# A change to a kernel

A Trainium2 kernel in raw Bass. Each change is traced through the code before it is run; then its result is given, and at the end why.

## The inputs

The reference program's inputs, by name, type and shape:

~~~text
x: float32 [1250, 1024]
src: int32 [20000]
dst: int32 [20000]
edge_type_8: int32 [20000]
L0_gnn_rms_w: float32 [1024]
L0_gnn_W_down: float32 [1024, 256]
L0_gnn_Wl: float32 [256, 256]
L0_gnn_Wr: float32 [256, 256]
L0_gnn_att: float32 [4, 64]
L0_gnn_W_up: float32 [256, 1024]
L1_gnn_W: float32 [1024, 1024]
L1_gnn_a: float32 [1, 2048]
L2_gnn_weight: float32 [8, 1024, 1024]
L2_gnn_root: float32 [1024, 1024]
L2_gnn_bias: float32 [1024]
L2_gnn_w_gate: float32 [2048, 1024]
L2_gnn_b_gate: float32 [1024]
L3_gnn_W: float32 [1024, 1024]
L3_gnn_b: float32 [1024]
~~~

## The kernel

This version passes the check below. Parts that the changes do not touch are left out, as marked.

~~~python
import concourse.bass as bass
from concourse import mybir
from contextlib import ExitStack
F32 = mybir.dt.float32
F32R = mybir.dt.float32r
F16 = mybir.dt.float16
I32 = mybir.dt.int32
ALU = mybir.AluOpType
ACT = mybir.ActivationFunctionType
AX = mybir.AxisListType
P = 128
N = 1250
D = 1024
E = 20000
NT = -(-N // P)
NP = NT * P
TAIL = N - (NT - 1) * P
KD = D // P
HALF = 512
R = 8
# ... lines 21 to 24 left out
SB = 32
NS = NP // SB
CA = EC + NT
CH2 = CA // 2
WG = -(-NS // 3)
LQ = -(-((E + NP + NS * (P - 1)) // P) // 4)
LS = 4 * LQ
CW = NP // 4
# ... lines 33 to 35 left out
AL = 320
PUTS_A1 = 72
BF16 = mybir.dt.bfloat16
QT = 4
QE = QT * P
# ... lines 41 to 46 stand in the diff
class Phase(ExitStack):
    def __init__(self, nc):
        super().__init__()
        self.nc, self.sems = nc, []
        self.callback(self.clear)
    def sem(self, name):
        self.sems.append(self.nc.alloc_semaphore(name))
        return self.sems[-1]
# ... lines 55 to 57 left out
class Count:
    def __init__(self, sem):
        self.sem, self.n = sem, 0
# ... lines 61 to 64 left out
class LayerNormRelu:
    def __init__(self, ctx, nc, tag, ps, deep=2, bufs=None):
        def sem(name):
            return ctx.sem(f"{tag}_{name}")
        def sb(name, shape, dt):
            return ctx.enter_context(nc.sbuf_tensor(f"{tag}_{name}", shape, dt))
        self.nc, self.ps, self.deep = nc, ps, deep
        self.h, self.hi, self.lo = bufs if bufs is not None else (
            sb("h", [P, 2, D], F32), sb("hi", [P, 2, KD, P], F32R), sb("lo", [P, 2, KD, P], F32R))
# ... lines 74 to 76 left out
        self.lo_ready = sem("lo_ready")
        self.used = sem("used")
        self.h_read = sem("h_read")
    def turn(self, pe, ident, b):
        pe.wait_ge(self.h_ready, b + 1)
        for half in range(2):
            if b >= self.deep:
                pe.wait_ge(self.lo_ready, 2 * (b - self.deep) + half + 1)
# ... lines 85 to 88 left out
    def part_hi(self, act, b):
        for half in range(2):
            act.wait_ge(self.turned, 2 * b + half + 1)
            if b >= 2 and half == 0:
                act.wait_ge(self.used, b - 1)
            self.nc.scalar.activation(self.hi[:, b % 2, 4 * half:4 * half + 4, :].rearrange("p k n -> p (k n)"),
                                      self.ps[2 * (b % self.deep) + half][:, :], ACT.Copy).then_inc(self.hi_ready, 1)
    def part_lo(self, dve, b):
        for half in range(2):
            dve.wait_ge(self.hi_ready, 2 * b + half + 1)
            self.nc.vector.tensor_tensor(self.lo[:, b % 2, 4 * half:4 * half + 4, :].rearrange("p k n -> p (k n)"),
                                         self.ps[2 * (b % self.deep) + half][:, :],
                                         self.hi[:, b % 2, 4 * half:4 * half + 4, :].rearrange("p k n -> p (k n)").bitcast(F32),
                                         ALU.subtract).then_inc(self.lo_ready, 1)
    def product(self, pe, b, w_hi, w_lo, banks, width=D, w_ready=None, between=None):
# ... lines 104 to 118 left out
class Norm:
    def __init__(self, nc, sb):
        self.nc = nc
        self.parts, self.mv = sb("parts", [P, NT, 2, 6]), sb("mv", [P, NT, 2])
        self.var, self.std = sb("var", [P, NT]), sb("std", [P, NT])
        self.rstd, self.shift = sb("rstd", [P, NT]), sb("shift", [P, NT])
    def begin(self, ctx, tag):
        self.s_var, self.s_std = ctx.sem(tag + "_var"), ctx.sem(tag + "_std")
        self.s_rstd, self.s_ready = ctx.sem(tag + "_rstd"), ctx.sem(tag + "_norm_ready")
# ... lines 128 to 138 left out
    def part_var(self, cols):
        self.nc.vector.tensor_scalar_add(self.var[:, cols], self.mv[:, cols, 1], LN_EPS).then_inc(self.s_var, 1)
    def part_vector(self, dve, cols, i):
        dve.wait_ge(self.s_std, i + 1)
        self.nc.vector.reciprocal(self.rstd[:, cols], self.std[:, cols]).then_inc(self.s_rstd, 1)
        dve.wait_ge(self.s_rstd, i + 1)
        self.nc.vector.scalar_tensor_tensor(out=self.shift[:, cols], in0=self.mv[:, cols, 0], scalar=-1.0, in1=self.rstd[:, cols],
                                            op0=ALU.mult, op1=ALU.mult).then_inc(self.s_ready, 1)
    def part_scalar(self, act, cols, i):
        act.wait_ge(self.s_var, i + 1)
        self.nc.scalar.activation(self.std[:, cols], self.var[:, cols], ACT.Sqrt).then_inc(self.s_std, 1)
    def scalar(self, act):
        act.wait_ge(self.s_var, 1)
        self.nc.scalar.activation(self.std[:, :], self.var[:, :], ACT.Sqrt).then_inc(self.s_std, 1)
        act.wait_ge(self.s_ready, 1)
def act_h(nc, act, ln, X, s, b):
    if b >= 2:
        act.wait_ge(ln.turned, 2 * (b - 2) + 2)
    nc.scalar.activation(ln.h[:, b % 2, :], X[:, b, :], ACT.Relu, bias=s.shift[:, b:b + 1],
                         scale=s.rstd[:, b:b + 1]).then_inc(ln.h_ready, 1)
class Weights:
    def __init__(self, ctx, nc, tag, dram, width=D, slots=4, stage=None):
        def sem(name):
            return ctx.sem(f"{tag}_{name}")
        self.nc, self.dram, self.slots = nc, dram, slots
        self.stage = ctx.enter_context(nc.sbuf_tensor(f"{tag}_stage", [P, slots, width], F32)) if stage is None else stage
        self.hi = ctx.enter_context(nc.sbuf_tensor(f"{tag}_hi", [P, KD, width], F32R))
        self.lo = ctx.enter_context(nc.sbuf_tensor(f"{tag}_lo", [P, KD, width], F32R))
        self.loaded = [sem(f"loaded{i}") for i in range(slots)]
        self.hi_out = sem("hi_out")
        self.lo_out = sem("lo_out")
    def load(self, sp, ks=range(KD)):
        for k in ks:
            if k >= self.slots:
                sp.wait_ge(self.lo_out, k - self.slots + 1)
            sp.dma_start(self.stage[:, k % self.slots, :], self.dram[k * P:(k + 1) * P, :]).then_inc(self.loaded[k % self.slots], 16)
    def part_hi(self, act, k):
        act.wait_ge(self.loaded[k % self.slots], 16 * (k // self.slots + 1))
        self.nc.scalar.activation(self.hi[:, k, :], self.stage[:, k % self.slots, :], ACT.Copy).then_inc(self.hi_out, 1)
    def part_lo(self, dve, k):
        dve.wait_ge(self.hi_out, k + 1)
        self.nc.vector.tensor_tensor(self.lo[:, k, :], self.stage[:, k % self.slots, :], self.hi[:, k, :].bitcast(F32),
                                     ALU.subtract).then_inc(self.lo_out, 1)
def row_broadcast(dram_row, width):
    return dram_row.rearrange("(a n) -> a n", a=1).to_broadcast([P, width])
def nodes_phase(nc, a, t, cst, X, ps, keep, st):
    with Phase(nc) as ctx:
        def sb(name, shape, dt=F32):
            return ctx.enter_context(nc.sbuf_tensor("e_" + name, shape, dt))
        def sem(name):
            return ctx.sem("e_" + name)
        ident, tri, along16 = cst["ident"], cst["tri"], cst["along16"]
        ln = LayerNormRelu(ctx, nc, "n0", ps, deep=1)
# ... lines 192 to 209 left out
        prod, acc = sb("prod", [P, 3 * CA]), sb("acc", [P, 3 * CA])
# ... lines 211 to 213 left out
        many, tiles, tiles16 = sb("many", [P, 1]), sb("tiles", [P, 1]), sb("tiles16", [P, 1], F16)
        base16, first = sb("base16", [P, NS], F16), sb("first", [P, 1])
# ... lines 216 to 220 left out
        RING = 6
# ... lines 222 to 233 left out
        s_w, s_edges, s_rms = sem("w_in"), sem("edges_in"), sem("rms_in")
# ... lines 235 to 240 left out
        s_tab = [sem(f"tab{i}") for i in range(XB)]
        s_chain = sem("v_chain")
# ... lines 243 to 247 left out
        s_spot, s_put, s_listed, s_ones = sem("spots_ready"), sem("puts_ready"), sem("listed"), sem("ones_set")
# ... lines 249 to 251 left out
        GROUPS = [range(g, min(g + 4, CA)) for g in range(0, CA, 4)]
# ... lines 253 to 371 left out
                nc.vector.tensor_scalar(keep["last"][:, :], ps[1][:, 65:65 + NS], -1.0, None, ALU.add)
# ... lines 373 to 629 left out
def softmax_phase(nc, a, t, cst, ps, keep):
    with Phase(nc) as ctx:
        def sb(name, shape, dt=F32):
            return ctx.enter_context(nc.sbuf_tensor("m_" + name, shape, dt))
        def sem(name):
            return ctx.sem("m_" + name)
# ... lines 636 to 638 left out
        NG, NX, NO, EARLY = 8, 4, 4, 16
# ... lines 640 to 653 left out
        s_chain = sem("v_chain")
# ... lines 655 to 710 left out
        def _(dve):
            chain = Count(s_chain)
# ... lines 713 to 722 left out
                nc.vector.tensor_tensor(oh[:, t0:t1, :], cst["along16"][:, 0:SB].unsqueeze(1).to_broadcast([P, t1 - t0, SB]),
                                        keep["dls16"][:, t0:t1].unsqueeze(2).to_broadcast([P, t1 - t0, SB]), ALU.is_equal).then_inc(s_oh, 1)
# ... lines 725 to 753 left out
            dve.wait_ge(s_eo, LQ)
            for c in range(HD):
                nc.vector.tensor_tensor_scan(hist[:, :, c], f[:, :], hist[:, :, c], 0.0, ALU.mult, ALU.add).then_inc(s_scan, 1)
            dve.wait_ge(s_scan, HD)
        @block.tensor
        def _(pe):
            def one_hots(n):
                pe.wait_ge(s_oh, 1 if 4 * n + 3 < EARLY else 2)
                if n >= 1:
                    pe.wait_ge(s_oht, n)
                for i in range(4):
                    last_ = nc.tensor.matmul(rep[i * SB:(i + 1) * SB, i * P:(i + 1) * P], oh[:, 4 * n + i, :], ident16[:, :], start=True, stop=True)
                last_.then_inc(s_rep, 1)
# ... lines 767 to 780 left out
            for i in range(LQ + 2):
# ... lines 782 to 803 left out
                if i < LQ:
                    pe.wait_ge(s_lg, i + 1)
                    if i >= 2:
                        pe.wait_ge(s_exp, i - 1)
# ... lines 808 to 814 stand in the diff
        def sem(name):
            return ctx.sem("u_" + name)
        ident, along16 = cst["ident"], cst["along16"]
        lsrc, bqs, dls, last, hist = keep["lsrc"], keep["bqs"], keep["dls"], keep["last"], keep["hist"]
        NR = 3
        tab = sb("tab", [P, NS, HD])
        den = sb("den", [P, NS])
        comb = sb("comb", [P, 2, H, P], F32R)
# ... lines 823 to 829 stand in the diff
        s_w, s_whi, s_wlo, s_tab, s_tab_g = sem("wu_in"), sem("wu_hi_out"), sem("wu_lo_out"), sem("tab_in"), sem("tab_in_g")
        s_norm, s_aT, s_hi, s_lo, s_up, s_xadd = sem("agg_normed"), sem("agg_turned"), sem("agg_hi"), sem("agg_lo"), sem("up_done"), sem("x_added")
        s_one, s_cmm, s_cout = sem("one_hots"), sem("counted"), sem("counts_copied")
        s_out = [sem(f"pairs_out{r}") for r in range(NR)]
# ... lines 834 to 854 stand in the diff
            for s in range(MINE, NS):
                n = nc.gpsimd.value_load(last[0:1, s:s + 1], min_val=0, max_val=LS - 1)
                pool.dma_start(tab[:, s, :], hist[:, bass.ds(n, 1), :].rearrange("p n d -> p (n d)")).then_inc(s_tab_g, 16)
        @block.scalar
# ... lines 859 to 865 stand in the diff
                    act.wait_ge(s_cmm, 4 * m + x + 1)
                    nc.scalar.activation(pairs[:, m % NR, x, :], ps[4 + x][:, 0:CW], ACT.Copy).then_inc(s_cout, 1)
                if m == FIRST - 4:
                    act.wait_ge(s_w, 32)
                    nc.scalar.activation(wu_hi[:, :, :], wu[:, :, :], ACT.Copy).then_inc(s_whi, 1)
                b = step_at(m)
                if 0 <= b < NT:
                    act.wait_ge(s_aT, b + 1)
# ... lines 874 to 879 stand in the diff
            def link(ins):
                chain.up(ins)
                dve.wait_ge(s_chain, chain.n)
            def one_hots(m):
                if m >= NR:
                    dve.wait_ge(s_cmm, 4 * (m - NR + 1))
# ... lines 886 to 893 stand in the diff
                    last_ = nc.vector.tensor_tensor(X[:, b, n * HALF:(n + 1) * HALF], X[:, b, n * HALF:(n + 1) * HALF], ps[2 + n][:, :], ALU.add)
                last_.then_inc(s_xadd, 1)
                dve.wait_ge(s_xadd, b + 1)
                st.tile(X, b, link)
            link(nc.vector.tensor_copy(srcf[:, :], lsrc[:, :]))
            link(nc.vector.tensor_scalar(quarter[:, :], srcf[:, :], float(CW), None, ALU.is_ge))
# ... lines 900 to 908 stand in the diff
                    nc.vector.tensor_copy(rowf[:, 0:1], row_i[:, :])
                    link(nc.vector.tensor_copy(lastf[:, :], last[:, :]))
                    link(nc.vector.tensor_scalar(rowf[:, 1:2], rowf[:, 0:1], float(LS // 2), None, ALU.add))
# ... lines 912 to 914 left out
                    nc.vector.tensor_copy(keep["sel"][:, :, 0], upto[:, :, 0])
                    link(nc.vector.tensor_tensor(keep["sel"][:, :, 1:NS], upto[:, :, 1:NS], upto[:, :, 0:NS - 1], ALU.subtract))
                if m == FIRST - 3:
                    dve.wait_ge(s_tab, 16 * MINE)
                    dve.wait_ge(s_tab_g, 16 * (NS - MINE))
                    link(nc.vector.tensor_scalar(den[:, :], tab[:, :, DH], 1e-16, None, ALU.add))
                    link(nc.vector.reciprocal(den[:, :], den[:, :]))
                    for g in range(NT // 2):
                        cut = slice(8 * g, 8 * g + 8)
                        nc.vector.tensor_tensor(tab[:, cut, 0:DH], tab[:, cut, 0:DH], den[:, cut].unsqueeze(2).to_broadcast([P, 8, DH]), ALU.mult).then_inc(s_norm, 1)
                    dve.wait_ge(s_whi, 1)
                    nc.vector.tensor_tensor(wu_lo[0:DH, :, :], wu[0:DH, :, :], wu_hi[0:DH, :, :].bitcast(F32), ALU.subtract).then_inc(s_wlo, 1)
                k = step_at(m)
                if 0 <= k - 1 < NT:
                    b = k - 1
                    dve.wait_ge(s_hi, b + 1)
                    nc.vector.tensor_tensor(comb[DH:P, b % 2, :, :].rearrange("p h (s d) -> p h s d", d=SB), ps[b % 2][DH:P, :].rearrange("p (s h d) -> p h s d", h=H, d=SB),
# ... lines 932 to 937 stand in the diff
                pe.wait_ge(s_norm, b // 2 + 1)
                if b >= 2:
                    pe.wait_ge(s_lo, b - 1)
# ... lines 941 to 944 left out
            def up(b):
                if b == 0:
                    pe.wait_ge(s_wlo, 1)
# ... lines 948 to 950 left out
                for h in range(H):
                    for n in range(2):
                        nc.tensor.matmul(ps[2 + n][:, :], comb[:, b % 2, h, :], wu_hi[:, h, n * HALF:(n + 1) * HALF], start=(h == 0), stop=False)
# ... lines 954 to 962 stand in the diff
                k = step_at(m)
                if 0 <= k < NT:
# ... lines 965 to 1125 stand in the diff
                                in_=keep["rec"][0:EP, c, :], in_offset=None).then_inc(done, 16)
    pool.wait_ge(done, 16 * len(columns))
def neighbour_phase(nc, a, t, cst, X, ps, st, h1, al, ar, dinv, keep):
    with Phase(nc) as ctx:
        def sb(name, shape, dt=F32):
            return ctx.enter_context(nc.sbuf_tensor("q_" + name, shape, dt))
        def sem(name):
            return ctx.sem("q_" + name)
# ... lines 1134 to 1149 left out
        s_off, s_whole, s_deg, s_root = sem("self_off"), sem("counts_copied"), sem("deg_done"), sem("deg_root")
        s_row, s_rowout = sem("al_turned"), sem("al_row_out")
        s_chain, s_u, s_ex, s_pr = sem("v_chain"), sem("u_ready"), sem("ex_ready"), sem("p_ready")
        s_phi, s_plo, s_hhi, s_hlo = sem("p_hi_out"), sem("p_lo_out"), sem("h1_hi_out"), sem("h1_lo_out")
        s_agg, s_neg, s_en, s_x, s_out = sem("agg_done"), sem("neg_ready"), sem("exp_ready"), sem("x_ready"), sem("x_out")
        s_bank, s_listed = sem("banks_read"), sem("listed")
        block = ctx.enter_context(nc.Block())
        @block.sync
        def _(sp):
            def counts_in(b):
                cols = t["counts"].rearrange("(k p) n -> p k n", p=P)[:, :, b * P:(b + 1) * P]
                sp.dma_start(p[:, b % CB, :, :], cols).then_inc(s_p[b % CB], 16)
            for b in range(CB):
                counts_in(b)
            for b in range(NT):
# ... lines 1165 to 1167 left out
                if b >= 2:
                    sp.wait_ge(s_x, b - 1)
                    sp.dma_start(t["x2"][(b - 2) * P:(b - 1) * P, :], X[:, b - 2, :]).then_inc(s_out, 16)
            for b in range(NT - 2, NT):
                sp.wait_ge(s_x, b + 1)
                sp.dma_start(t["x2"][b * P:(b + 1) * P, :], X[:, b, :]).then_inc(s_out, 16)
            sp.wait_ge(s_out, 16 * NT)
# ... lines 1175 to 1217 left out
        def _(dve):
            chain = Count(s_chain)
# ... lines 1220 to 1316 left out
def relations_phase(nc, a, t, cst, X, ps, st, keep):
    with Phase(nc) as ctx:
        def sb(name, shape, dt=F32):
            return ctx.enter_context(nc.sbuf_tensor("r_" + name, shape, dt))
        def sem(name):
            return ctx.sem("r_" + name)
        ident, along, bq = cst["ident"], cst["along"], keep["bq"]
# ... lines 1324 to 1327 left out
        WS, YB, GB, CB, HB = 4, 3, 2 * QT, 2, 6
        weight, root, gate = a["L2_gnn_weight"], a["L2_gnn_root"], a["L2_gnn_w_gate"]
# ... lines 1330 to 1334 left out
        FIRST = [R * NT + 3, 2 * R * NT + 3]
# ... lines 1336 to 1339 left out
        stage = sb("stage", [P, WS, HALF])
        w_hi, w_lo = sb("w_hi", [P, KD, HALF], F32R), sb("w_lo", [P, KD, HALF], F32R)
# ... lines 1342 to 1353 left out
        s_w, s_whi, s_wlo, s_wfree = [sem(f"w_in{i}") for i in range(WS)], sem("w_hi_out"), sem("w_lo_out"), sem("w_used")
        s_prod, s_yev, s_dev, s_yout = sem("products"), sem("y_copied"), sem("u_or_z_read"), [sem(f"y_out{i}") for i in range(YB)]
        s_meta, s_split, s_bias, s_u0 = sem("list_in"), sem("list_split"), sem("gate_bias_in"), sem("bias_in")
        s_chain = sem("v_chain")
        s_oh, s_cmm, s_cadd = sem("one_hots"), sem("counted"), sem("counts_added")
# ... lines 1359 to 1435 left out
            def w_part(n):
                act.wait_ge(s_w[n % WS], 16 * (n // WS + 1))
                if n >= KD:
                    act.wait_ge(s_wfree, n - KD + 1)
                nc.scalar.activation(w_hi[:, n % KD, :], stage[:, n % WS, :], ACT.Copy).then_inc(s_whi, 1)
# ... lines 1441 to 1494 left out
            def w_part(n):
                dve.wait_ge(s_whi, n + 1)
                nc.vector.tensor_tensor(w_lo[:, n % KD, :], stage[:, n % WS, :], w_hi[:, n % KD, :].bitcast(F32), ALU.subtract).then_inc(s_wlo, 1)
            def one_hots(i, u):
                cols = slice(i * QT, (i + 1) * QT)
                nc.vector.tensor_tensor(oht[:, u, :].rearrange("p (t r) -> p t r", r=R), along[:, 0:R].unsqueeze(1).to_broadcast([P, QT, R]),
                                        meta[:, cols, 2].unsqueeze(2).to_broadcast([P, QT, R]), ALU.is_equal)
                return nc.vector.tensor_tensor(oh[:, u, :].rearrange("p (t d) -> p t d", d=P), along[:, :].unsqueeze(1).to_broadcast([P, QT, P]),
                                               dl[:, cols].unsqueeze(2).to_broadcast([P, QT, P]), ALU.is_equal)
            def count(i):
                if i >= CB:
                    dve.wait_ge(s_cmm, i - CB + 1)
                one_hots(i, i % CB).then_inc(s_oh, 1)
# ... lines 1508 to 1671 left out
def tail_phase(nc, a, t, cst, X, x_at, ps, st, dinv, out):
    with Phase(nc) as ctx:
        def sb(name, shape, dt=F32):
            return ctx.enter_context(nc.sbuf_tensor("z_" + name, shape, dt))
        def at_next():
            return -(-nc.sbuf_base // 32) * 32
        def placed(name, shape, dt, offset):
            return nc.alloc_sbuf_tensor_at("z_" + name, shape, dt, offset=offset)
        def sem(name):
            return ctx.sem("z_" + name)
        ident = cst["ident"]
        st.begin(ctx, "l3s")
        stage = sb("stage", [P, 4, D])
        wa_hi, wa_lo = sb("wa_hi", [P, KD, HALF], F32R), sb("wa_lo", [P, KD, HALF], F32R)
        h = sb("h", [P, 2, D])
        hi, lo = sb("hi", [P, 2, KD, P], F32R), sb("lo", [P, 2, KD, P], F32R)
# ... lines 1688 to 1697 left out
        ln = LayerNormRelu(ctx, nc, "l3", ps, bufs=(h, hi, lo))
        arrived = [sem("in0"), sem("in1")]
        s_turn, s_hi, s_lo, s_mm, s_th, s_z, s_x, s_out = (sem(n) for n in (
            "turned", "hi_out", "lo_out", "product_done", "tanh_ready", "z_ready", "x_ready", "x3_out"))
        s_in, s_wturn, s_whi, s_wlo, s_bias = [sem(f"w_in{o}") for o in range(KD)], sem("w_turned"), sem("w_hi_out"), sem("w_lo_out"), sem("bias_in")
# ... lines 1703 to 1705 left out
        s_chain = sem("v_chain")
        EARLY, LATE = slice(0, 8), slice(8, NT)
# ... lines 1708 to 1770 left out
            def w_part(g):
                act.wait_ge(s_wturn, g + 1)
                nc.scalar.activation(group(g)[2], w_bank(g)[:, :].rearrange("p (k n) -> p k n", n=P), ACT.Copy).then_inc(s_whi, 1)
# ... lines 1774 to 1825 left out
            def w_part(g):
                dve.wait_ge(s_whi, g + 1)
                nc.vector.tensor_tensor(group(g)[3], w_bank(g)[:, :].rearrange("p (k n) -> p k n", n=P), group(g)[2].bitcast(F32), ALU.subtract).then_inc(s_wlo, 1)
# ... lines 1829 to 1914 left out
        def _(pe):
# ... lines 1916 to 1976 left out
            for b in range(1, NT):
# ... lines 1978 to 1981 left out
                for k in range(KD):
                    if k % 4 == 0:
                        pe.wait_ge(ln.lo_ready, 2 * b + k // 4 + 1)
                    half_step(b, k, 0)
                    last = half_step(b, k, 1)
                last.then_inc(ln.used, 1)
# ... lines 1988 to 1999 left out
def constants(nc, cst, t):
    with Phase(nc) as ctx:
# ... lines 2002 to 2010 left out
        def _(pool):
            nc.gpsimd.iota(pads[:, :, :], pattern=[[0, LT], [0, REC]], base=0, channel_multiplier=R).then_inc(s_pads, 1)
            nc.gpsimd.memset(cst["ident"][:, :], 0.0).then_inc(s_set, 1)
# ... lines 2014 to 2016 left out
            nc.gpsimd.memset(cst["tri"][:, :], 1.0).then_inc(s_set, 1)
# ... lines 2018 to 2025 left out
        def _(dve):
# ... lines 2027 to 2030 left out
            nc.vector.tensor_copy(cst["along"][:, :], along_i[:, :])
def gnn_kernel(nc, a, out, stop=None):
    t = {"xl": nc.dram_tensor("t_xl", [NP, XL], F32, kind="Internal").ap(),
# ... lines 2034 to 2039 stand in the diff
         "tiles": nc.dram_tensor("t_tiles", [LS, P * CW], F16, kind="Internal").ap()}
    for n in ("x2", "x3", "h2", "zx"):
        t[n] = nc.dram_tensor("t_" + n, [NP, D], F32, kind="Internal").ap()
    with Phase(nc) as ctx:
        def sb(name, shape, dt=F32):
            return ctx.enter_context(nc.sbuf_tensor(name, shape, dt))
        ps = [ctx.enter_context(nc.psum_tensor(f"bank{i}", [P, HALF], F32)) for i in range(8)]
        cst = {"ident": sb("ident", [P, P]), "tri": sb("tri", [P, CA], F16), "ident16": sb("ident16", [P, P], F16), "along": sb("along", [P, P]),
               "ones": sb("ones", [P, 2]), "ones16": sb("ones16", [P, 2], F16)}
        x_at = -(-nc.sbuf_base // 32) * 32
        X = sb("x", [P, NT, D])
        al, ar, dinv = sb("al", [P, NT]), sb("ar", [P, NT]), sb("dinv", [P, NT])
        constants(nc, cst, t)
        st = Norm(nc, sb)
# ... lines 2054 to 2059 stand in the diff
                keep["lsrc"], keep["bqs"] = listed("lsrc", [P, LS], I32), listed("bqs", [P, LS], I32)
                keep["rst"], keep["dls"], keep["att"] = listed("rst", [P, LS]), listed("dls", [P, LS]), listed("att", [P, HID])
                cst["unit"], cst["along16"] = listed("unit", [P, CA], F16), listed("along16", [P, AL], F16)
                keep["dls16"] = listed("dls16", [P, LS], F16)
                keep["oh"], keep["last"] = listed("oh", [P, LS, SB], F16), listed("last", [P, NS], I32)
# ... lines 2065 to 2073 stand in the diff
_INS = ["x", "src", "dst", "edge_type_8", "L0_gnn_rms_w", "L0_gnn_W_down", "L0_gnn_Wl", "L0_gnn_Wr", "L0_gnn_att", "L0_gnn_W_up",
        "L1_gnn_W", "L1_gnn_a", "L2_gnn_weight", "L2_gnn_root", "L2_gnn_bias", "L2_gnn_w_gate", "L2_gnn_b_gate", "L3_gnn_W", "L3_gnn_b"]
def kernel(**inputs):
    import numpy as _np
# ... lines 2078 to 2090 left out
~~~

## The check

Each version is built for the chip and then run in the instruction-level simulator with its race detector on. The run must end, and the outputs must be finite and agree with the reference within bounds. A version can fail by a data race, a semaphore race, a deadlock, NaN or inf, wrong values, a read of memory that it has not written, or a refusal by the build. The simulator fills memory that was never written with NaN and refuses most reads of bytes that still belong to an earlier tile.

## Change 1, to the kernel above

~~~diff
--- before.py
+++ after.py
@@ -41,6 +41,8 @@
 NQ = (E + NT * (QE - 1)) // QE
 LT = NQ * QT
 CC = EC // 2
+PRE = 5
+M1 = 30
 REC = 3
 XB = 4
 LN_EPS = 1e-5
@@ -808,7 +810,7 @@
                     for x in range(4):
                         last_ = nc.tensor.transpose(vb[i % 2][:, x * P:(x + 1) * P], spread[:, i % 2, x, :, :].rearrange("p h d -> p (h d)"), ident[:, :])
                     last_.then_inc(s_v, 1)
-def up_phase(nc, a, t, cst, X, ps, keep, st):
+def up_phase(nc, a, t, cst, X, ps, keep, st, stage_at):
     with Phase(nc) as ctx:
         def sb(name, shape, dt=F32):
             return ctx.enter_context(nc.sbuf_tensor("u_" + name, shape, dt))
@@ -823,7 +825,7 @@
         wu, wu_hi, wu_lo = sb("wu", [P, H, D]), sb("wu_hi", [P, H, D], F32R), sb("wu_lo", [P, H, D], F32R)
         srcf, part = sb("srcf", [P, LS]), sb("part", [P, LS])
         quarter = sb("quarter", [P, LS])
-        col16, row16 = sb("col16", [P, LS], F16), sb("row16", [P, LS], F16)
+        col, row16 = sb("col", [P, LS]), sb("row16", [P, LS], F16)
         one_r, one_c = sb("one_r", [P, NR, 4, P], F16), sb("one_c", [P, NR, 4, CW], F16)
         pairs = sb("pairs", [P, NR, 4, CW], F16)
         lastf, row_i, rowf, upto = sb("lastf", [P, NS]), sb("row_i", [P, 1], I32), sb("rowf", [P, 2]), sb("upto", [P, 2, NS])
@@ -834,21 +836,36 @@
         s_chain, s_iota = sem("v_chain"), sem("iota")
         block = ctx.enter_context(nc.Block())
         FIRST = 16
-        STEPS = [FIRST + 11 * k // 4 for k in range(NT + 3)]
+        STEPS = [FIRST + k for k in range(NT + 3)]
         MINE = 12
-        assert STEPS[-1] < LQ
+        EARLY = slice(0, 8)
+        assert STEPS[-1] < M1
+        stage = nc.alloc_sbuf_tensor_at("u_stage", [P, PRE, D], F32, offset=stage_at)
+        st.begin(ctx, "us")
+        s_cols, s_kept, s_stage = sem("columns_ready"), sem("lists_out"), sem("w_in")
         def step_at(m):
             return STEPS.index(m) if m in STEPS else -1
         @block.sync
         def _(sp):
-            for m in range(LQ):
+            sp.wait_ge(s_cols, 1)
+            sp.dma_start(t["cols"], col[:, :]).then_inc(s_kept, 16)
+            sp.dma_start(t["rows"], row16[:, :]).then_inc(s_kept, 16)
+            sp.dma_start(t["along"], along16[:, :]).then_inc(s_kept, 16)
+            for m in range(M1):
                 if m < MINE:
                     n = nc.sync.value_load(last[0:1, m:m + 1], min_val=0, max_val=LS - 1)
                     sp.dma_start(tab[:, m, :], hist[:, bass.ds(n, 1), :].rearrange("p n d -> p (n d)")).then_inc(s_tab, 16)
                 sp.wait_ge(s_cout, 4 * m + 4)
                 sp.dma_start(t["tiles"][4 * m:4 * m + 4, :].rearrange("x (p c) -> p x c", c=CW), pairs[:, m % NR, :, :]).then_inc(s_out[m % NR], 16)
+                if m == FIRST:
+                    sp.wait_ge(s_tab, 16 * MINE)
+                    sp.wait_ge(s_tab_g, 16 * (NS - MINE))
+                    for k in range(PRE):
+                        sp.dma_start(stage[:, k, :], a["L1_gnn_W"][k * P:(k + 1) * P, :]).then_inc(s_stage, 16)
             for r in range(NR):
-                sp.wait_ge(s_out[r], 16 * len(range(r, LQ, NR)))
+                sp.wait_ge(s_out[r], 16 * len(range(r, M1, NR)))
+            sp.wait_ge(s_kept, 48)
+            sp.wait_ge(s_stage, 16 * PRE)
         @block.gpsimd
         def _(pool):
             nc.gpsimd.iota(row_i[:, :], pattern=[[1, 1]], base=0, channel_multiplier=1).then_inc(s_iota, 1)
@@ -859,7 +876,7 @@
         def _(act):
             for x in range(2):
                 act.dma_start(wu[x * DH:(x + 1) * DH, :, :], a["L0_gnn_W_up"].rearrange("(h j) n -> j h n", j=DH)).then_inc(s_w, 16)
-            for m in range(LQ):
+            for m in range(M1):
                 if m >= NR:
                     act.wait_ge(s_out[m % NR], 16 * (m // NR))
                 for x in range(4):
@@ -874,6 +891,7 @@
                     if b >= 2:
                         act.wait_ge(s_up, b - 1)
                     nc.scalar.activation(comb[:, b % 2, :, :].rearrange("p h (s d) -> p h s d", d=SB), ps[b % 2][:, :].rearrange("p (s h d) -> p h s d", h=H, d=SB), ACT.Copy).then_inc(s_hi, 1)
+            st.part_scalar(act, EARLY, 0)
         @block.vector
         def _(dve):
             chain = Count(s_chain)
@@ -886,8 +904,8 @@
                 cut = slice(4 * m, 4 * m + 4)
                 nc.vector.tensor_tensor(one_r[:, m % NR, :, :], along16[:, 0:P].unsqueeze(1).to_broadcast([P, 4, P]),
                                         row16[:, cut].unsqueeze(2).to_broadcast([P, 4, P]), ALU.is_equal)
-                nc.vector.tensor_tensor(one_c[:, m % NR, :, :], along16[:, 0:CW].unsqueeze(1).to_broadcast([P, 4, CW]),
-                                        col16[:, cut].unsqueeze(2).to_broadcast([P, 4, CW]), ALU.is_equal).then_inc(s_one, 1)
+                for x in range(4):
+                    nc.vector.tensor_scalar(one_c[:, m % NR, x, :], along16[:, 0:CW], col[:, 4 * m + x:4 * m + x + 1], None, ALU.is_equal).then_inc(s_one, 1)
             def up_add(b):
                 dve.wait_ge(s_up, b + 1)
                 for n in range(2):
@@ -900,9 +918,10 @@
             for q in range(2, 4):
                 link(nc.vector.tensor_scalar(part[:, :], srcf[:, :], float(q * CW), None, ALU.is_ge))
                 link(nc.vector.tensor_tensor(quarter[:, :], quarter[:, :], part[:, :], ALU.add))
-            nc.vector.scalar_tensor_tensor(out=col16[:, :], in0=quarter[:, :], scalar=-float(CW), in1=srcf[:, :], op0=ALU.mult, op1=ALU.add)
+            nc.vector.scalar_tensor_tensor(out=col[:, :], in0=quarter[:, :], scalar=-float(CW), in1=srcf[:, :], op0=ALU.mult, op1=ALU.add)
             link(nc.vector.scalar_tensor_tensor(out=row16[:, :], in0=quarter[:, :], scalar=float(SB), in1=dls[:, :], op0=ALU.mult, op1=ALU.add))
-            for m in range(LQ):
+            nc.vector.sem_inc(s_cols, 1)
+            for m in range(M1):
                 one_hots(m)
                 if m == 2:
                     dve.wait_ge(s_iota, 1)
@@ -932,6 +951,9 @@
                                             comb[DH:P, b % 2, :, :].rearrange("p h (s d) -> p h s d", d=SB).bitcast(F32), ALU.subtract).then_inc(s_lo, 1)
                 if 0 <= k - 3 < NT:
                     up_add(k - 3)
+                if k - 3 == EARLY.stop - 1:
+                    st.part_var(EARLY)
+            st.part_vector(dve, EARLY, 0)
         @block.tensor
         def _(pe):
             def turn(b):
@@ -954,9 +976,9 @@
                     for n in range(2):
                         last_ = nc.tensor.matmul(ps[2 + n][:, :], comb[0:DH, b % 2, h, :], wu_lo[0:DH, h, n * HALF:(n + 1) * HALF], start=False, stop=(h == H - 1))
                 last_.then_inc(s_up, 1)
-            for m in range(LQ):
-                pe.wait_ge(s_one, m + 1)
+            for m in range(M1):
                 for x in range(4):
+                    pe.wait_ge(s_one, 4 * m + x + 1)
                     if m >= 1:
                         pe.wait_ge(s_cout, 4 * (m - 1) + x + 1)
                     nc.tensor.matmul(ps[4 + x][:, 0:CW], one_r[:, m % NR, x, :], one_c[:, m % NR, x, :], start=True, stop=True).then_inc(s_cmm, 1)
@@ -965,161 +987,214 @@
                     turn(k)
                 if 0 <= k - 2 < NT:
                     up(k - 2)
-def product_phase(nc, a, t, cst, X, ps, st, tag, weight, finish, keep, new_norm=True):
+def attention_phase(nc, a, t, cst, X, ps, st, h1, al, ar, keep, stage_at):
     with Phase(nc) as ctx:
-        ln = LayerNormRelu(ctx, nc, tag, ps, deep=1)
-        if new_norm:
-            st.begin(ctx, tag + "s")
-        w = Weights(ctx, nc, tag + "w", weight, slots=2)
-        done = ctx.sem(tag + "_read")
-        f = finish(ctx, ln, done)
+        def sb(name, shape, dt=F32):
+            return ctx.enter_context(nc.sbuf_tensor("a_" + name, shape, dt))
+        def sem(name):
+            return ctx.sem("a_" + name)
+        def placed(name, shape, dt, offset):
+            return nc.alloc_sbuf_tensor_at("a_" + name, shape, dt, offset=stage_at + offset)
+        a_row = a["L1_gnn_a"].rearrange("a n -> (a n)")
+        assert -(-nc.sbuf_base // 32) * 32 == stage_at
+        stage = sb("stage", [P, PRE, D])
+        NR = 3
+        one_r, one_c = placed("one_r", [P, NR, 4, P], F16, 0), placed("one_c", [P, NR, 4, CW], F16, NR * 8 * P)
+        pairs = placed("pairs", [P, NR, 4, CW], F16, NR * 8 * (P + CW))
+        HN, WIDE = LS // 2, 2 * CW
+        c_in, c_out = placed("c_in", [P, 3, 2, WIDE], F16, 0), placed("c_out", [P, 2, WIDE], F32, 12 * WIDE)
+        ln = LayerNormRelu(ctx, nc, "a1", ps, deep=1)
+        st.begin(ctx, "a1s")
+        w_hi, w_lo = sb("w_hi", [P, KD, D], F32R), sb("w_lo", [P, KD, D], F32R)
+        vec, prod = sb("vec", [P, 2 * D]), sb("prod", [P, D])
+        col, row16, along16 = sb("col", [P, LS]), sb("row16", [P, LS], F16), sb("along16", [P, AL], F16)
+        s_w, s_whi, s_wlo = [sem(f"w_in{k}") for k in range(PRE, KD)], sem("w_hi_out"), sem("w_lo_out")
+        s_vec, s_chain, s_listed, done = sem("vec_in"), sem("v_chain"), sem("listed"), sem("read")
+        s_lists, s_one, s_cmm, s_cout = sem("lists_in"), sem("one_hots"), sem("counted"), sem("counts_copied")
+        s_out = [sem(f"pairs_out{r}") for r in range(NR)]
+        s_cin = [sem(f"tiles_in{r}") for r in range(3)]
+        s_sum, s_cev, s_sumout = sem("tiles_summed"), sem("sums_copied"), [sem(f"counts_out{r}") for r in range(2)]
+        LATE = slice(8, NT)
         sel = keep["sel"]
-        CHUNKS, HN, WIDE = P // 2, LS // 2, 2 * CW
-        CUTS = [(0, CW), (CW, CW)]
-        GROUPS = [(c, j) for c in range(CHUNKS) for j in range(len(CUTS))]
-        c_in = ctx.enter_context(nc.sbuf_tensor(tag + "_c_in", [P, 3, 2, WIDE], F16))
-        c_out = ctx.enter_context(nc.sbuf_tensor(tag + "_c_out", [P, 2, WIDE], F32))
-        s_cin = [ctx.sem(f"{tag}_tiles_in{r}") for r in range(3)]
-        s_sum, s_cev, s_cout = ctx.sem(tag + "_tiles_summed"), ctx.sem(tag + "_sums_copied"), [ctx.sem(f"{tag}_counts_out{r}") for r in range(2)]
+        COUNTS = [(m, x) for m in range(M1, LQ) for x in range(4)]
+        CHUNKS = P // 2
+        SUMS = [(c, j) for c in range(CHUNKS) for j in range(2)]
+        GAPS = 3 * KD
+        C_END, S_AT, S_END = 4 * GAPS + 12, 4 * GAPS + 18, (NT - 1) * GAPS - 3
+        def spread_over(n, first, end):
+            at = {}
+            for i in range(n):
+                at.setdefault(first + i * (end - first) // n, []).append(i)
+            return at
+        counts_at, sums_at = spread_over(len(COUNTS), 0, C_END), spread_over(len(SUMS), S_AT, S_END)
+        def within(at, b):
+            return [i for g in range((b - 1) * GAPS, b * GAPS) for i in at.get(g, [])] if b >= 1 else []
+        def quads_for(b):
+            first = {COUNTS[i][0]: g for g in counts_at for i in counts_at[g] if COUNTS[i][1] == 0}
+            return [m for m in range(M1, LQ) if (b - 1) * GAPS + GAPS // 2 <= first[m] < b * GAPS + GAPS // 2]
         block = ctx.enter_context(nc.Block())
-        def groups_of(b):
-            return range(len(GROUPS) * (b - 1) // (NT - 1), len(GROUPS) * b // (NT - 1)) if b >= 1 else range(0)
         @block.sync
         def _(sp):
-            f.sync(sp)
-            w.load(sp)
+            sp.dma_start(col[:, :], t["cols"]).then_inc(s_lists, 16)
+            sp.dma_start(row16[:, :], t["rows"]).then_inc(s_lists, 16)
+            sp.dma_start(along16[:, :], t["along"]).then_inc(s_lists, 16)
+            for k in range(PRE, KD):
+                sp.wait_ge(s_wlo, k - PRE + 1)
+                sp.dma_start(stage[:, k - PRE, :], a["L1_gnn_W"][k * P:(k + 1) * P, :]).then_inc(s_w[k - PRE], 16)
+            sp.dma_start(vec[:, :], row_broadcast(a_row, 2 * D)).then_inc(s_vec, 16)
+            for i in range(LQ - M1):
+                sp.wait_ge(s_cout, 4 * i + 4)
+                sp.dma_start(t["tiles"][4 * (M1 + i):4 * (M1 + i) + 4, :].rearrange("x (p c) -> p x c", c=CW), pairs[:, i % NR, :, :]).then_inc(s_out[i % NR], 16)
+            for r in range(NR):
+                sp.wait_ge(s_out[r], 16 * len(range(r, LQ - M1, NR)))
+            sp.wait_ge(s_cmm, len(COUNTS))
             for c in range(CHUNKS + 2):
                 if c < CHUNKS:
                     if c >= 3:
-                        sp.wait_ge(s_sum, len(CUTS) * (c - 2))
+                        sp.wait_ge(s_sum, 2 * (c - 2))
                     for x in range(2):
                         sp.dma_start(c_in[0:HN, c % 3, x, :], t["tiles"][x * HN:(x + 1) * HN, c * WIDE:(c + 1) * WIDE]).then_inc(s_cin[c % 3], 16)
                 if c >= 2:
                     e = c - 2
                     q, d0 = e // 16, 2 * (e % 16)
-                    sp.wait_ge(s_cev, len(CUTS) * (e + 1))
+                    sp.wait_ge(s_cev, 2 * (e + 1))
                     sp.dma_start(t["counts"].rearrange("(s d) n -> s d n", d=SB)[:, d0:d0 + 2, q * CW:(q + 1) * CW],
-                                 c_out[0:NS, e % 2, :].rearrange("s (d n) -> s d n", d=2)).then_inc(s_cout[e % 2], 16)
+                                 c_out[0:NS, e % 2, :].rearrange("s (d n) -> s d n", d=2)).then_inc(s_sumout[e % 2], 16)
             for r in range(2):
-                sp.wait_ge(s_cout[r], 16 * (CHUNKS // 2))
+                sp.wait_ge(s_sumout[r], 16 * (CHUNKS // 2))
         @block.gpsimd
         def _(pool):
-            f.gpsimd(pool)
+            list_puts(nc, pool, t, keep, s_listed, range(PUTS_A1))
         @block.scalar
         def _(act):
-            if new_norm:
-                st.scalar(act)
-            f.before_h(act, 0)
+            def w_part(k):
+                if k >= PRE:
+                    act.wait_ge(s_w[k - PRE], 16)
+                nc.scalar.activation(w_hi[:, k, :], stage[:, k % PRE, :], ACT.Copy).then_inc(s_whi, 1)
+            def count_out(i):
+                m, x = COUNTS[i]
+                q = m - M1
+                act.wait_ge(s_cmm, i + 1)
+                if i == 0:
+                    act.wait_ge(s_wlo, KD)
+                if q >= NR and x == 0:
+                    act.wait_ge(s_out[q % NR], 16 * (q // NR))
+                nc.scalar.activation(pairs[:, q % NR, x, :], ps[2 + i % 2][:, 0:CW], ACT.Copy).then_inc(s_cout, 1)
+            def sum_out(g):
+                c, j = SUMS[g]
+                act.wait_ge(s_sum, g + 1)
+                if c >= 2 and j == 0:
+                    act.wait_ge(s_sumout[c % 2], 16 * (c // 2))
+                nc.scalar.activation(c_out[0:NS, c % 2, j * CW:(j + 1) * CW], ps[2 + g % 2][0:NS, 0:CW], ACT.Copy).then_inc(s_cev, 1)
             act_h(nc, act, ln, X, st, 0)
-            for b in range(NT + 1):
+            w_part(0)
+            ln.part_hi(act, 0)
+            for k in range(1, 3):
+                w_part(k)
+            act_h(nc, act, ln, X, st, 1)
+            for k in range(3, KD):
+                w_part(k)
+            for b in range(1, NT + 1):
+                if b + 1 == LATE.start:
+                    st.part_scalar(act, LATE, 0)
+                    act.wait_ge(st.s_ready, 1)
                 if b + 1 < NT:
-                    f.before_h(act, b + 1)
                     act_h(nc, act, ln, X, st, b + 1)
                 if b < NT:
-                    if b == 0:
-                        for k in range(KD):
-                            w.part_hi(act, k)
-                            if k == 1:
-                                ln.part_hi(act, b)
-                    else:
-                        ln.part_hi(act, b)
-                for g in groups_of(b - 1):
-                    c, j = GROUPS[g]
-                    c0, n = CUTS[j]
-                    act.wait_ge(s_sum, g + 1)
-                    if c >= 2 and j == 0:
-                        act.wait_ge(s_cout[c % 2], 16 * (c // 2))
-                    nc.scalar.activation(c_out[0:NS, c % 2, c0:c0 + n], ps[2 + g % 2][0:NS, 0:n], ACT.Copy).then_inc(s_cev, 1)
-                if b >= 1:
-                    f.scalar(act, b - 1)
+                    ln.part_hi(act, b)
+                for i in within(counts_at, b - 1):
+                    count_out(i)
+                for g in within(sums_at, b - 1):
+                    sum_out(g)
+                act.wait_ge(ln.used, b)
+                for n in range(2):
+                    last = nc.scalar.activation(h1[:, b - 1, n * HALF:(n + 1) * HALF], ps[4 + 2 * ((b - 1) % 2) + n][:, :], ACT.Copy)
+                last.then_inc(done, 1)
         @block.vector
         def _(dve):
-            if new_norm:
-                st.vector(dve)
-            for b in range(NT + 1):
+            def w_part(k):
+                dve.wait_ge(s_whi, k + 1)
+                nc.vector.tensor_tensor(w_lo[:, k, :], stage[:, k % PRE, :], w_hi[:, k, :].bitcast(F32), ALU.subtract).then_inc(s_wlo, 1)
+            def one_hots(m):
+                q = m - M1
+                if q == 0:
+                    dve.wait_ge(s_wlo, KD)
+                    dve.wait_ge(s_lists, 48)
+                if q >= NR:
+                    dve.wait_ge(s_cmm, 4 * (q - NR + 1))
+                nc.vector.tensor_tensor(one_r[:, q % NR, :, :], along16[:, 0:P].unsqueeze(1).to_broadcast([P, 4, P]),
+                                        row16[:, 4 * m:4 * m + 4].unsqueeze(2).to_broadcast([P, 4, P]), ALU.is_equal)
+                for x in range(4):
+                    nc.vector.tensor_scalar(one_c[:, q % NR, x, :], along16[:, 0:CW], col[:, 4 * m + x:4 * m + x + 1], None, ALU.is_equal).then_inc(s_one, 1)
+            def ends(b):
                 if b == 0:
-                    for k in range(KD):
-                        w.part_lo(dve, k)
-                        if k == 1:
-                            ln.part_lo(dve, b)
-                elif b < NT:
+                    dve.wait_ge(s_vec, 16)
+                dve.wait_ge(done, b + 1)
+                for j, out in enumerate((al, ar)):
+                    if 2 * b + j > 0:
+                        dve.wait_ge(s_chain, 2 * b + j)
+                    nc.vector.tensor_tensor_reduce(out=prod[:, :], in0=h1[:, b, :], in1=vec[:, j * D:(j + 1) * D], scale=1.0, scalar=0.0,
+                                                   op0=ALU.mult, op1=ALU.add, accum_out=out[:, b:b + 1]).then_inc(s_chain, 1)
+            st.part_var(LATE)
+            w_part(0)
+            ln.part_lo(dve, 0)
+            for k in range(1, KD):
+                w_part(k)
+            for m in quads_for(0):
+                one_hots(m)
+            for b in range(1, NT + 1):
+                if b == 7:
+                    st.part_vector(dve, LATE, 0)
+                if b < NT:
                     ln.part_lo(dve, b)
-                if b >= 1:
-                    f.vector(dve, b - 1)
-            f.vector_end(dve)
+                for m in quads_for(b):
+                    one_hots(m)
+                ends(b - 1)
+            dve.wait_ge(s_chain, 2 * NT)
         @block.tensor
         def _(pe):
+            def count(i):
+                m, x = COUNTS[i]
+                pe.wait_ge(s_one, i + 1)
+                if i >= 2:
+                    pe.wait_ge(s_cout, i - 1)
+                nc.tensor.matmul(ps[2 + i % 2][:, 0:CW], one_r[:, (m - M1) % NR, x, :], one_c[:, (m - M1) % NR, x, :], start=True, stop=True).then_inc(s_cmm, 1)
             def sum_of_tiles(g):
-                c, j = GROUPS[g]
-                c0, n = CUTS[j]
+                c, j = SUMS[g]
+                if g < 2:
+                    pe.wait_ge(s_cout, len(COUNTS) - 1 + g)
                 if j == 0:
                     pe.wait_ge(s_cin[c % 3], 32 * (c // 3 + 1))
                 if g >= 2:
                     pe.wait_ge(s_cev, g - 1)
                 for x in range(2):
-                    last = nc.tensor.matmul(ps[2 + g % 2][0:NS, 0:n], sel[0:HN, x, :], c_in[0:HN, c % 3, x, c0:c0 + n], start=(x == 0), stop=(x == 1))
+                    last = nc.tensor.matmul(ps[2 + g % 2][0:NS, 0:CW], sel[0:HN, x, :], c_in[0:HN, c % 3, x, j * CW:(j + 1) * CW], start=(x == 0), stop=(x == 1))
                 last.then_inc(s_sum, 1)
-            def sums(b, k):
-                todo = groups_of(b)
-                for g in todo[len(todo) * max(k - 1, 0) // 6:len(todo) * max(k, 0) // 6]:
-                    sum_of_tiles(g)
             ln.turn(pe, cst["ident"][:, :], 0)
             for b in range(NT):
                 if b + 1 < NT:
                     ln.turn(pe, cst["ident"][:, :], b + 1)
                 if b >= 2:
                     pe.wait_ge(done, b - 1)
-                ln.product(pe, b, w.hi, w.lo, [ps[4 + 2 * (b % 2)], ps[5 + 2 * (b % 2)]], w_ready=w.lo_out, between=sums)
-class Finish:
-    def __init__(self, nc, ctx, ln, done, ps, X):
-        self.nc, self.ln, self.done, self.ps, self.X = nc, ln, done, ps, X
-        self.make(ctx)
-    def make(self, ctx):
-        pass
-    def bank(self, b, n):
-        return self.ps[4 + 2 * (b % 2) + n]
-    def sync(self, sp):
-        pass
-    def gpsimd(self, pool):
-        pass
-    def before_h(self, act, b):
-        pass
-    def scalar(self, act, b):
-        pass
-    def vector(self, dve, b):
-        pass
-    def vector_end(self, dve):
-        pass
-def attention_phase(nc, a, t, cst, X, ps, st, h1, al, ar, keep):
-    a_row = a["L1_gnn_a"].rearrange("a n -> (a n)")
-    class F(Finish):
-        def make(self, ctx):
-            def sem(name):
-                return ctx.sem("a_" + name)
-            self.vec = ctx.enter_context(nc.sbuf_tensor("a_vec", [P, 2 * D], F32))
-            self.prod = ctx.enter_context(nc.sbuf_tensor("a_prod", [P, D], F32))
-            self.vec_in, self.chain, self.listed = sem("vec_in"), sem("v_chain"), sem("listed")
-        def gpsimd(self, pool):
-            list_puts(nc, pool, t, keep, self.listed, range(PUTS_A1))
-        def sync(self, sp):
-            sp.dma_start(self.vec[:, :], row_broadcast(a_row, 2 * D)).then_inc(self.vec_in, 16)
-        def scalar(self, act, b):
-            act.wait_ge(self.ln.used, b + 1)
-            for n in range(2):
-                last = nc.scalar.activation(h1[:, b, n * HALF:(n + 1) * HALF], self.bank(b, n)[:, :], ACT.Copy)
-            last.then_inc(self.done, 1)
-        def vector(self, dve, b):
-            if b == 0:
-                dve.wait_ge(self.vec_in, 16)
-            dve.wait_ge(self.done, b + 1)
-            for j, out in enumerate((al, ar)):
-                if 2 * b + j > 0:
-                    dve.wait_ge(self.chain, 2 * b + j)
-                nc.vector.tensor_tensor_reduce(out=self.prod[:, :], in0=h1[:, b, :], in1=self.vec[:, j * D:(j + 1) * D], scale=1.0, scalar=0.0,
-                                               op0=ALU.mult, op1=ALU.add, accum_out=out[:, b:b + 1]).then_inc(self.chain, 1)
-        def vector_end(self, dve):
-            dve.wait_ge(self.chain, 2 * NT)
-    product_phase(nc, a, t, cst, X, ps, st, "a1", a["L1_gnn_W"], lambda ctx, ln, done: F(nc, ctx, ln, done, ps, X), keep)
+                for k in range(KD):
+                    if k % 4 == 0:
+                        pe.wait_ge(ln.lo_ready, 2 * b + k // 4 + 1)
+                    if b == 0:
+                        pe.wait_ge(s_wlo, k + 1)
+                    for j, (x_, w_, first, end) in enumerate(((ln.hi, w_hi, k == 0, False), (ln.hi, w_lo, False, False), (ln.lo, w_hi, False, k == KD - 1))):
+                        for n in range(2):
+                            last = nc.tensor.matmul(ps[4 + 2 * (b % 2) + n][:, :], x_[:, b % 2, k, :], w_[:, k, n * HALF:(n + 1) * HALF], start=first, stop=end)
+                        if b >= 1 and not end:
+                            for i in counts_at.get((b - 1) * GAPS + 3 * k + j, []):
+                                count(i)
+                            for g in sums_at.get((b - 1) * GAPS + 3 * k + j, []):
+                                sum_of_tiles(g)
+                last.then_inc(ln.used, 1)
+                if b >= 1:
+                    for i in counts_at.get(b * GAPS - 1, []):
+                        count(i)
+                    for g in sums_at.get(b * GAPS - 1, []):
+                        sum_of_tiles(g)
 def list_puts(nc, pool, t, keep, done, columns):
     for c in columns:
         pool.indirect_dma_start(out=t["list"][:, :], out_offset=bass.IndirectOffsetOnAxis(ap=keep["cell"][0:EP, c:c + 1], axis=0),
@@ -2034,6 +2109,9 @@
          "xr": nc.dram_tensor("t_xr", [NP, 2 * HID], F32, kind="Internal").ap(),
          "list": nc.dram_tensor("t_list", [LT * P, REC], I32, kind="Internal").ap(),
          "inv": nc.dram_tensor("t_inv", [NP * R, 1], F32, kind="Internal").ap(),
+         "cols": nc.dram_tensor("t_cols", [P, LS], F32, kind="Internal").ap(),
+         "rows": nc.dram_tensor("t_rows", [P, LS], F16, kind="Internal").ap(),
+         "along": nc.dram_tensor("t_along", [P, AL], F16, kind="Internal").ap(),
          "y0": nc.dram_tensor("t_y0", [NP * R, HALF], F32, kind="Internal").ap(),
          "y1": nc.dram_tensor("t_y1", [NP * R, HALF], F32, kind="Internal").ap(),
          "counts": nc.dram_tensor("t_counts", [NP, NP], F32, kind="Internal").ap(),
@@ -2054,6 +2132,7 @@
         keep = {"bq": sb("bq", [P, NQ], I32), "sel": sb("sel", [P, 2, NS], F16)}
         with nc.sbuf_tensor("rec", [P, EC, REC], I32) as rec, nc.sbuf_tensor("cell", [P, EC], I32) as cell:
             keep["rec"], keep["cell"] = rec, cell
+            stage_at = -(-nc.sbuf_base // 32) * 32 + 4 * NT * D
             with ExitStack() as lists:
                 def listed(name, shape, dt=F32):
                     return lists.enter_context(nc.sbuf_tensor(name, shape, dt))
@@ -2065,9 +2144,9 @@
                 nodes_phase(nc, a, t, cst, X, ps, keep, st)
                 keep["hist"] = listed("hist", [P, LS, HD])
                 softmax_phase(nc, a, t, cst, ps, keep)
-                up_phase(nc, a, t, cst, X, ps, keep, st)
+                up_phase(nc, a, t, cst, X, ps, keep, st, stage_at)
             with nc.sbuf_tensor("h1", [P, NT, D], F32) as h1:
-                attention_phase(nc, a, t, cst, X, ps, st, h1, al, ar, keep)
+                attention_phase(nc, a, t, cst, X, ps, st, h1, al, ar, keep, stage_at)
             neighbour_phase(nc, a, t, cst, X, ps, st, h1, al, ar, dinv, keep)
         relations_phase(nc, a, t, cst, X, ps, st, keep)
         tail_phase(nc, a, t, cst, X, x_at, ps, st, dinv, out)
~~~

### Trace

1. Hunks in order.
- Constants `PRE = 5`, `M1 = 30`.
- `up_phase`: `col` becomes F32, `one_c` comes from four `tensor_scalar` (`s_one` counts by 4), STEPS are packed, the loop stops at M1, and `u_stage` is placed at `stage_at`. `s_cols`, `s_kept`, `s_stage` and the EARLY norm (`us` semaphores) are added.
- `product_phase`, `Finish` and the old `attention_phase` go. A new `attention_phase` has `a_stage`, placed `one_r`/`one_c`/`pairs`/`c_in`/`c_out`, count and sum matmuls on banks 2 and 3, and tables `counts_at`, `sums_at`, `quads_for`.
- DRAM `cols`, `rows`, `along`.
- `stage_at` is computed and passed.

2. Numbers. NP = 1280, NS = 40, CW = 320. LQ: 20000 + 1280 + 40*127 = 26360, //128 = 205, and `-(-205 // 4)` = 52. LS = 208, KD = 8, NT = 10, GAPS = 24.

3. `up_phase` steps: STEPS = 16..28, below 30, so the assert holds. Can the packing form a cycle? At step k, DVE does lo(k-1), then `up_add(k-3)`; PE does `turn(k)`, `up(k-2)`; ACT does hi(k). lo(k-1) needs hi(k-1), from ACT's previous step. hi(k) waits `s_up >= k-1`, given by `up(k-2)` in PE's step k, which uses lo(k-2) from DVE's step k-1. `up_add(k-3)` needs `up(k-3)` from PE's step k-1. No cycle among the printed waits; the head of `up` is left out.

4. `one_c`: the increments for quad m are 4m+1..4m+4, and PE waits `4 * m + x + 1`. `one_r` precedes the first of them on VectorE's FIFO queue. The slot guard `s_cmm >= 4*(m-2)` is unchanged. The scalar is a [P,1] fp32 operand, which the Trainium skill allows beside an fp16 stream. Closed.

5. `u_stage` against live lists. Lists before `hist`: 4*832 + 1024 + 352 + 640 + 416 + 13312 + 160 = 19232 bytes, with HID = 256 taken from the H and DH views. `hist` is 208*65*4 = 54080 bytes, thus [19232, 73312). Stage covers [40960, 61440), inside `hist`. The last readers of `hist` are the `tab` DMAs, and SP waits `s_tab, 16 * MINE` and `s_tab_g, 16 * (NS - MINE)` first. That order closes.

6. Is `a_stage` written under its own name? Slices 0..4 are written only as `u_stage`; SP ends with `s_stage, 16 * PRE`, and the assert ties the addresses. The bytes are written and ordered, but whether the simulator counts them as another tensor's is not settled by these lines. This remains a modest risk.

7. Space in the new attention phase, padded to 32. Constants 1696, X 40960, al/ar/dinv 192, Norm 832, bq and sel 384, rec and cell about 2560 (EC is left out; 160 taken): 46624. Add h1 40960, stage 20480, ln 24576, weights 65536, vec and prod 12288, lists 1888: 212352. Usable is about 212992. It fits by some 640 bytes.

8. Overlays in `a_stage`: one_r [0,3072), one_c to 10752, pairs to 18432; c_in [0,7680), c_out to 12800. Writing `one_r` waits `s_wlo, KD`; the first `pairs` write does too. c_in DMAs follow all `s_out` waits and `s_cmm, len(COUNTS)` = 88. c_out writes follow `s_sum`, hence c_in. No overlap is left unordered.

9. Banks: `turn` uses 0 and 1, count and sum 2 and 3, product 4..7. Count i waits `s_cout >= i-1`; sums 0 and 1 wait 87 and 88. Closed.

10. Can the schedule of counts stall? COUNTS has 22*4 = 88 entries and C_END = 108, so count i sits at key i*108//88. Product b on PE covers keys 24(b-1) to 24b-1. The first keys of quads q = 0..21 are 0, 4, 9, 14, 19, 24, 29, 34, 39, 44, 49, 54, 58, 63, 68, 73, 78, 83, 88, 93, 98, 103.

11. `quads_for(b)` takes first keys in [24b-12, 24b+12): b=0 gives q 0..2, b=1 gives 3..7, b=2 gives 8..12, b=3 gives 13..17, b=4 gives 18..21. DVE runs these between `part_lo(b)` and `ends(b-1)`. `one_hots` with q >= 3 waits `s_cmm, 4 * (q - NR + 1)`, so it needs count 4q-9.

12. The last quad of each trip:
- b=1, q=7: count 19, key 2052//88 = 23, the last key of product 1. It is met by the trailing `counts_at.get(b * GAPS - 1, [])`.
- b=2, q=12: count 39, key 4212//88 = 47, the last key of product 2. Met.
- b=3, q=17 (m=47): wait for 60, so count 59 is needed; key 6372//88 = 72. Product 3 ends at key 71; key 72 is k=0, j=0 of product 4.

13. Can PE reach key 72 while DVE waits in trip 3? After product 3, counts 0..58 are issued (58 is at 6264//88 = 71), so `s_cmm` is at most 59. Before product 4, PE runs `turn(5)`, and with deep=1 it waits `lo_ready >= 2*(5-1)+0+1 = 9`. Product 4 itself starts with `pe.wait_ge(ln.lo_ready, 2 * b + k // 4 + 1)`, also 9. `part_lo` for b = 0..3 gives 8. The ninth increment is in `ln.part_lo(dve, 4)`, DVE's trip 4, behind the wait for 60 on the same in-order queue.

14. Is there another source? `s_cmm` is incremented only in `count`, and `lo_ready` only in `part_lo`. PE therefore waits for DVE and DVE for PE. The closing of slots in step 8 concerned memory only and stands; this is a cycle of progress, independent of timing.

15. Remaining places. The LATE norm: DVE does `part_vector` first in trip 7, ACT waits `s_ready` at b=7, no cycle. The sums occupy keys 114..212, within products 5..9, with ACT evacuating product b-1 in trip b after `part_hi(b)`, whose turn PE issued before that product. `s_cols` is raised after a `link` wait, so both columns are complete before the DMAs.

16. Forecast: the run should stop in the new attention phase, with DVE held at `s_cmm >= 60` in trip 3 and PE at `lo_ready >= 9`. That is certain on every schedule. The handover of `u_stage` to `a_stage` would be met earlier but only possibly is a fault, so the deadlock ranks first.

Verdict before the run: it deadlocks (chance of passing: 3 in 100).

### Result

The version read memory that it had not written, or went out of bounds.

~~~text
RuntimeError: Attempt to read data for sbuf tensor a_stage (id: 139) accessed memory that's potentially conflicting with
  - u_stage_10837 (line 843, 
~~~

## Trying a fix

Step 6: the read of `a_stage` meets bytes last written as `u_stage` (10837, line 843; message cut there). Attention must read through the old handle while `a_stage` reserves the space. Steps 12 and 13's separate stall also needs q=17 moved to trip 4.

~~~diff
--- before.py
+++ after.py
@@ -841,5 +841,5 @@
         EARLY = slice(0, 8)
         assert STEPS[-1] < M1
-        stage = nc.alloc_sbuf_tensor_at("u_stage", [P, PRE, D], F32, offset=stage_at)
+        stage = keep["stage"] = nc.alloc_sbuf_tensor_at("u_stage", [P, PRE, D], F32, offset=stage_at)
         st.begin(ctx, "us")
         s_cols, s_kept, s_stage = sem("columns_ready"), sem("lists_out"), sem("w_in")
@@ -998,5 +998,6 @@
         a_row = a["L1_gnn_a"].rearrange("a n -> (a n)")
         assert -(-nc.sbuf_base // 32) * 32 == stage_at
-        stage = sb("stage", [P, PRE, D])
+        sb("stage", [P, PRE, D])
+        stage = keep["stage"]
         NR = 3
         one_r, one_c = placed("one_r", [P, NR, 4, P], F16, 0), placed("one_c", [P, NR, 4, CW], F16, NR * 8 * P)
@@ -1032,5 +1033,5 @@
         def quads_for(b):
             first = {COUNTS[i][0]: g for g in counts_at for i in counts_at[g] if COUNTS[i][1] == 0}
-            return [m for m in range(M1, LQ) if (b - 1) * GAPS + GAPS // 2 <= first[m] < b * GAPS + GAPS // 2]
+            return [m for m in range(M1, LQ) if (b - 1) * GAPS + GAPS // 2 - 1 <= first[m] < b * GAPS + GAPS // 2 - 1]
         block = ctx.enter_context(nc.Block())
         @block.sync
~~~

Slices 0 to 4 are now written and read under one handle, and the reservation adds no bytes. The shifted window moves only q=17, first key 83, to trip 4; its count 59 at key 72 lies in product 4, and q=21's count 75 at key 92 does too. All 22 quads stay covered. The remaining risk is whether the simulator accepts the older handle beneath the reservation, or a fault further on. Chance of passing: 80 in 100.

The patched version passed the check.

The run confirms that reading the prefetched slices through the handle that wrote them satisfies the check. That half moves no byte and changes no order; it only quiets the check. The shifted window alters the schedule and, by the count, removes the cycle; no run tested it alone, and no chip run is shown. It gives up q = 17's place in trip 3.

## Why change 1 failed

The check's own text and the message decide: most reads of bytes that still belong to an earlier tile are refused, and this one was, even though the new tensor lies at the same address. Before the change, `Weights` filled and read its `stage` through one tensor inside one phase.

For this fault only the checker objects, as far as the printed lines show. SP waits `s_stage, 16 * PRE`, the full DMA count that the DMA page of the Trainium skill requires, before its stream ends. That the next phase's reads come after that wait rests on the end of the block and on `Phase.clear`, whose lines are left out; the patched version passed the check with the race detector on.

The trace in hindsight. Step 6 went wrong. Its claim that slices 0..4 "are written only as `u_stage`" is too wide, since the DMA loop over `range(PRE, KD)` later writes slices 0 to 2 through `a_stage`; it holds up to the first read of each slice, which is what counts here. The step then left the matter as "a modest risk", though by the check's text most such reads are refused. `act.wait_ge(s_w[k - PRE], 16)`, which guards only k of 5 and above, showed that the first reads use a name not yet written. Step 16 therefore ranked an earlier refusal below a later stop.

The cycle in steps 11 to 14 recounts correctly, but no run showed it, because the refusal came first. In the patched version trip 3 takes q 13 to 16, whose largest wait is 56; count 55 has key 67, inside product 3.

To carry over. When a phase prefetches data at a fixed offset for a later phase, check that the later phase reads through the tensor that the DMA wrote: an equal address does not pass this simulator's ownership check.
